# A change to a kernel

A Trainium2 kernel in raw Bass. Each change is traced through the code before it is run; then its result is given, and at the end why.

## The inputs

From the reference program:

~~~python
kernel_name = 'mk_vit_tower_d2_tok_img256_r4_6ba091'
~~~

The reference program's inputs, by name, type and shape:

~~~text
x: float32 [64, 3, 224, 224]
L0_tok_W: float32 [64, 768]
L0_tok_b: float32 [64]
L0_attn_Wq: float32 [512, 64]
L0_attn_Wk: float32 [64, 64]
L0_attn_Wv: float32 [64, 64]
L0_attn_Wo: float32 [64, 512]
L0_ffn_Wg: float32 [8, 64]
L0_ffn_bg: float32 [8]
L0_ffn_W1: float32 [8, 256, 64]
L0_ffn_b1: float32 [8, 256]
L0_ffn_W2: float32 [8, 64, 256]
L0_ffn_b2: float32 [8, 64]
L1_attn_ln1_g: float32 [64]
L1_attn_ln1_b: float32 [64]
L1_attn_Wx: float32 [64, 256]
L1_attn_bx: float32 [256]
L1_attn_Wq: float32 [32, 4]
L1_attn_Wk: float32 [32, 4]
L1_attn_Wv: float32 [32, 32]
L1_attn_Wo: float32 [256, 64]
L1_attn_bo: float32 [64]
L1_attn_ln2_g: float32 [64]
L1_attn_ln2_b: float32 [64]
L1_attn_W1: float32 [64, 256]
L1_attn_b1: float32 [256]
L1_attn_W2: float32 [256, 64]
L1_attn_b2: float32 [64]
L1_ffn_attention_mask: float32 [8, 1, 1, 1024]
L1_ffn_wr: float32 [64, 1]
L1_ffn_br: float32 [1]
L1_ffn_w1: float32 [64, 256]
L1_ffn_b1: float32 [256]
L1_ffn_w2: float32 [256, 64]
L1_ffn_b2: float32 [64]
~~~

## The kernel

This version passes the check below. Parts that the changes do not touch are left out, as marked.

~~~python
from contextlib import ExitStack
import numpy as np
import concourse.bass as bass
from concourse import mybir
F32 = mybir.dt.float32
F32R = mybir.dt.float32r
ALU = mybir.AluOpType
ACT = mybir.ActivationFunctionType
AX_X = mybir.AxisListType.X
C = 64
PATCH = 16
SIDE = 14
TOK = SIDE * SIDE
CH = TOK // 2
G = 4
PAIR = 2 * TOK
IMG_ROW = 64
HALF_PX = PATCH // 2
QUADS = 8
HEADS = 8
EXPERTS = 8
EP = EXPERTS // 2
HCH = 2 * EXPERTS
LH, LR, LD = 8, 4, 32
# ... lines 25 to 28 left out
LN = {"a": 3, "m": 4, "3": 3, "4": 3, "5": 3, "6": 3}
# ... lines 30 to 35 stand in the diff
    if isinstance(value, int) and value <= 0:
        return
    eng.wait_ge(sem, value)
def wait_apart(eng, waits, sem, value):
    at_least(eng, sem, value)
    if not isinstance(value, int):
        eng.sem_inc(waits, 1)
class Links:
    def __init__(self, eng, sem, j, n):
        self.eng, self.sem, self.base, self.n, self.k = eng, sem, j * n, n, 0
    def mark(self, ins):
        self.k += 1
        ins.then_inc(self.sem, 1)
    def wait(self):
        self.eng.wait_ge(self.sem, self.base + self.k)
    def link(self, ins):
        self.mark(ins)
# ... lines 53 to 60 stand in the diff
    NP = B // 2
    with ExitStack() as ctx:
# ... lines 63 to 66 left out
        bank = [ctx.enter_context(nc.psum_tensor(f"bank{i}", [128, 512], F32)) for i in range(8)]
        v_dram = nc.dram_tensor("v_scratch", (NP, 2, C, TOK), F32, kind="Internal").ap()
        ctx_dram = nc.dram_tensor("ctx_scratch", (NP, 2, TOK, HEADS * C), F32, kind="Internal").ap()
        ident = sb("ident", [128, 128])
# ... lines 71 to 76 left out
        half = sb("half", [CH, G])
# ... lines 78 to 82 left out
        w1_hi = sb("w1_hi", [128, HCH, 128], F32R)
        w1_lo = sb("w1_lo", [128, HCH, 128], F32R)
        w2_t = sb("w2_t", [128, EP, 2, 128])
        wqk_hi, wqk_lo = sb("wqk_hi", [128, 64], F32R), sb("wqk_lo", [128, 64], F32R)
        wxa = sb("wxa", [128, 2, C + 1])
        wx_dup = sb("wx_dup", [128, 2, 2 * C])
        bdq, bdk = sb("bdq", [128, 2, 32]), sb("bdk", [128, 2, 32])
        bdv = sb("bdv", [128, 128])
        vt = sb("vt", [128, 2, C + 1])
        u_w = sb("u_w", [C + 1, LH, C])
        q_bias = sb("q_bias", [CH, 32])
        k_bias = sb("k_bias", [32, 1])
        m1_hi, m1_lo = sb("m1_hi", [128, 256], F32R), sb("m1_lo", [128, 256], F32R)
        f1_hi, f1_lo = sb("f1_hi", [128, 256], F32R), sb("f1_lo", [128, 256], F32R)
        m1_bias = sb("m1_bias", [128, 2])
        wr_hi, wr_lo = sb("wr_hi", [128, CH], F32R), sb("wr_lo", [128, CH], F32R)
        m2_w, f2_w = sb("m2_w", [128, 2, C]), sb("f2_w", [128, 2, C])
        tok_b = sb("tok_b", [128, 1])
        g1_dup, g2_dup = sb("g1_dup", [128, 1]), sb("g2_dup", [128, 1])
        g1_aug = sb("g1_aug", [C + 1, 1])
        ln1b, ln2b = sb("ln1b", [C, 1]), sb("ln2b", [C, 1])
        bx_c = sb("bx_c", [128, 2])
        mb1_c, fb1_c = sb("mb1_c", [128, 2]), sb("fb1_c", [128, 2])
# ... lines 106 to 108 left out
        bo_b, mb2_b, fb2_b = sb("bo_b", [CH, C]), sb("mb2_b", [CH, C]), sb("fb2_b", [CH, C])
        br_b = sb("br_b", [CH, 1])
        wk_dup = sb("wk_dup", [C, 128])
        wv_n, wg_n = sb("wv_n", [C, 2 * C]), sb("wg_n", [EXPERTS, 2 * C])
        wx_n = sb("wx_n", [C, 256])
        wo1_n = sb("wo1_n", [128, 2, C])
        q1_n, k1_n, v1_n = sb("q1_n", [128, LR]), sb("k1_n", [128, LR]), sb("v1_n", [128, LD])
        m1_n, f1_n = sb("m1_n", [128, 256]), sb("f1_n", [128, 256])
        wr_n = sb("wr_n", [128, 1])
        h = sb("h", [CH, NP, G, C])
        x_sb = sb("x_sb", [128, SIDE, SIDE * PATCH])
# ... lines 120 to 136 left out
        prob_t = [sb(f"prob_t{c}", [128, 2 * HEADS * CH]) for c in range(2)]
        ctx_sb = [sb(f"ctx_sb{c}", [CH, HEADS * C]) for c in range(2)]
# ... lines 139 to 146 stand in the diff
        gs = sb("gs", [CH, G, EXPERTS])
# ... lines 148 to 157 left out
        x_m, x_l1, x_l2, x_l3 = (x_parts[:, k * PAIR:(k + 1) * PAIR] for k in range(4))
        turned = prob_t[0][0:CH, 0:3 * G * 2 * C].rearrange("p (k g d c) -> p k g d c", k=3, g=G, d=2)
        y_m, y_2, x4 = (turned[:, k] for k in range(3))
        tie_w = prob_t[1][0:CH, 0:G * TOK].rearrange("p (g t) -> p g t", g=G)
        w_b = prob_t[1][0:CH, G * TOK:G * TOK + PAIR]
        base3 = prob_t[1][0:CH, G * TOK + PAIR:G * TOK + PAIR + G * C].rearrange("p (g c) -> p g c", g=G)
        fx, h4, o_t, o_sb = (ctx_sb[k // 2][:, :].rearrange("p (k g c) -> p k g c", k=2, g=G)[:, k % 2] for k in range(4))
        hid2, hid3 = (ctx_r[0][m][:, :, :].rearrange("p (k m) t -> p k (m t)", k=2) for m in range(2))
# ... lines 166 to 179 left out
        w_i = sb("w_i", [CH, G])
        rank_w = sb("rank_w", [CH, G])
        w_sel = sb("w_sel", [CH, G])
        S = {}
# ... lines 184 to 190 stand in the diff
             "v_written v_ld0 v_ld1 g_ready g_kept scores_ready max_ready exp_done pt_ready pt_dve pt_act "
             "pv_ready pv_kept back_ready ctx_norm ctx_wr0 ctx_wr1 ctx_ld00 ctx_ld01 ctx_ld10 ctx_ld11 wo_ready wo_sum wo_turned wo_added recip_done")
        sems("sp_waits pe_waits dve_waits")
        sems("xm_t xm_hi xm_split gate_ready gate_link gate_exp comb_ready comb_stored cb_ready cb_stored ff1_ready "
# ... lines 195 to 197 left out
        sems("l2_xt l2_hi l2_split l2_ff l2_gelu l2_out l2_h4 l2_base")
        sems("l3_xt l3_hi l3_split l3_w l3_wb l3_wi l3_wis l3_rank l3_ff l3_gelu l3_out l3_t l3_mul l3_fin l3_base "
             "l3_stored")
        v_ld = (S["v_ld0"], S["v_ld1"])
        x_ld = (S["x_ld0"], S["x_ld1"])
# ... lines 203 to 209 stand in the diff
        def g_cols(g):
            c, m = g // 2, g % 2
            return slice(m * TOK + c * CH, m * TOK + (c + 1) * CH)
# ... lines 213 to 217 left out
        def free_slot(eng, kind, j, k):
            s = slot_of(kind, j, k) - 2
            while s >= -len(SLOTS):
                n, what = s // len(SLOTS), SLOTS[s % len(SLOTS)]
                before = n + (what[0] == "g")
                if 0 <= before < NP:
                    if what[0] == "g":
                        eng.wait_ge(S["g_kept"], 4 * before + 2 * int(what[1]) + 2)
                    else:
# ... lines 227 to 249 stand in the diff
                L.append((f1_n[k * C:(k + 1) * C, :], a["L1_ffn_w1"]))
                L.append((wr_n[k * C:(k + 1) * C, :], a["L1_ffn_wr"]))
# ... lines 252 to 269 left out
            L.append((fb1_c[:, :], a["L1_ffn_b1"].rearrange("(k p) -> p k", k=2)))
            L.append((f2_w[:, :, :], a["L1_ffn_w2"].rearrange("(k p) o -> p k o", k=2)))
# ... lines 272 to 292 stand in the diff
                sp.dma_start(ctx_dram[j, m, c * CH:(c + 1) * CH, :], ctx_sb[c][:, :]).then_inc(ctx_wr[c], 16)
            def read_ctx(j, m):
                for c in range(2):
                    wait_apart(sp, S["sp_waits"], ctx_wr[c], 16 * (2 * j + m + 1))
                at_least(sp, S["wo_ready"], j - 1)
                src = ctx_dram[j, m].rearrange("s n -> (s n)").rearrange("(k p t) -> p k t", k=4, t=TOK)
# ... lines 299 to 302 left out
            def read_v(j, m):
                wait_apart(sp, S["sp_waits"], S["v_written"], 16 * (j + 1))
                wait_apart(sp, S["sp_waits"], S["pv_ready"], 4 * j - 2 + 2 * m)
                src = v_dram[j, m].rearrange("o s -> (o s)").rearrange("(k p d) -> p k d", k=2, d=C)
                sp.dma_start(v_tok[:, m, :, :], src).then_inc(v_ld[m], 16)
            def body1(i, live):
                def at(lag, step, *args):
                    if live(lag):
                        step(i - lag, *args)
                at(4, write_ctx, 3)
                at(3, write_ctx, 0)
                at(3, read_v, 1)
# ... lines 315 to 323 stand in the diff
            for j in range(0, NP):
                sp.wait_ge(S["l3_fin"], j + 1)
                for c in range(2):
                    dst = out.rearrange("(j m) (c p) d -> j c p m d", m=2, c=2)[j, c]
                    sp.dma_start(dst, o_sb[:, 2 * c:2 * c + 2, :]).then_inc(S["l3_stored"], 16)
            sp.wait_ge(S["l3_stored"], 32 * NP)
        @block.gpsimd
        def _(pool):
# ... lines 332 to 355 left out
            def norm_apply(j, n):
                tt = nc.gpsimd.tensor_tensor
                scale = rstd[n][:, :].unsqueeze(2).to_broadcast([CH, G, C])
                pool.wait_ge(S[f"pow_{n}"], POW[n] * j + 2)
                if n == "3":
                    at_least(pool, S["l1_x3b"], j)
                    at_least(pool, S["ln_4"], LN["4"] * j)
                    dst = x3
                else:
                    at_least(pool, S["ln_m"], LN["m"] * j)
                    dst = centred
                tt(dst[:, :, :], h[:, j], mv[n][:, :, 0:1].to_broadcast([CH, G, C]),
                   ALU.subtract).then_inc(S[f"pow_{n}"], 1)
                pool.wait_ge(S[f"pow_{n}"], POW[n] * j + 3)
                if n == "3":
                    tt(x3[:, :, :], x3[:, :, :], scale, ALU.mult).then_inc(S["ln_3"], 1)
# ... lines 372 to 377 stand in the diff
                pool.wait_ge(S["l3_base"], j + 1)
                at_least(pool, S["l3_stored"], 32 * j)
                nc.gpsimd.tensor_tensor(o_sb[:, :, :], o_t[:, :, :], base3[:, :, :], ALU.add).then_inc(S["l3_fin"], 1)
            pool.wait_ge(S["consts_ready"], 14)
            def spread_x(j, k):
                m, half = k // 2, k % 2
                pool.wait_ge(x_ld[m], 48 * (j + 1))
                if k == 0:
# ... lines 386 to 393 stand in the diff
                def at(lag, step, *args):
                    if live(lag):
                        step(i - lag, *args)
                at(1, rstd_pow, "a")
                at(0, spread_x, 0)
# ... lines 399 to 405 stand in the diff
                if ep > 1:
                    pool.wait_ge(S["prod_sum"], 3 * j + ep - 1)
                nc.gpsimd.tensor_tensor(prod[:, 0, :], prod[:, 0, :], prod[:, ep, :],
                                        ALU.add).then_inc(S["prod_sum"], 1)
# ... lines 410 to 434 left out
                def at(lag, step, *args):
                    if live(lag):
                        step(i - lag, *args)
# ... lines 438 to 454 left out
        def _(pe):
            pe.wait_ge(S["w_first"], 16 * N_FIRST)
            pe.wait_ge(S["consts_ready"], 14)
            def begin(name, *needs):
                at_least(pe, S["setup_done"], idx[name] - 7)
                for n in needs:
                    pe.wait_ge(S["setup_done"], idx[n] + 1)
            def done(ins):
                ins.then_inc(S["setup_mm"], 1)
            def mm(o, l, r, start=True, stop=True):
                return nc.tensor.matmul(o, l, r, start=start, stop=stop)
            def flat(t):
                return t[:, :, :, :].rearrange("p g k c -> p g (k c)")
# ... lines 468 to 481 left out
            begin("wo")
            for k in range(4):
# ... lines 484 to 544 stand in the diff
            def tok_part(j, q0, q1):
                if q0 == 0:
                    pe.wait_ge(S["x_spread"], 4 * (j + 1))
# ... lines 548 to 561 left out
            def turn_norm(y, o, ln, j, ready):
                pe.wait_ge(S[ln], LN[ln[3:]] * (j + 1))
                for g in range(G):
                    last = nc.tensor.transpose(o[:, g_cols(g)], y[:, g, 0:2 * C], ident[0:CH, 0:CH])
                last.then_inc(S[ready], 1)
# ... lines 567 to 641 left out
            def body1(i, live):
                def at(lag, step, *args):
                    if live(lag):
                        step(i - lag, *args)
# ... lines 646 to 687 left out
                at(2, weigh_v, 1)
# ... lines 689 to 695 stand in the diff
                    o = bank[4][0:CH, PAIR + g * EXPERTS:PAIR + (g + 1) * EXPERTS]
                    mm(o, x_m[:, g_cols(g)], wg_hi[:, :], start=True, stop=False)
# ... lines 698 to 704 left out
            def spread_gate(j, ep):
                if ep == 0:
                    pe.wait_ge(S["comb_stored"], j + 1)
                else:
                    pe.wait_ge(S["cb_stored"], EP * j + ep)
                mm(bank[4][:, 0:PAIR], pick_r[:, ep, :], comb_t[:, :]).then_inc(S["cb_ready"], 1)
            def ff1(j, u):
                for q in (2 * u, 2 * u + 1):
# ... lines 713 to 719 stand in the diff
                    at_least(pe, S["moe_added"], j)
                at_least(pe, S["prod_done"], EP * j + ep - 1)
# ... lines 722 to 778 left out
            def mlp_in(j, k, b, start, ready, gelu, hi, lo, x):
                if k == 0:
                    pe.wait_ge(S[start], j + 1)
                else:
                    pe.wait_ge(S[gelu], 2 * j + 1)
                mm2(bank[b][:, 0:PAIR], hi[:, k * 128:(k + 1) * 128], lo[:, k * 128:(k + 1) * 128],
                    x[:, :]).then_inc(S[ready], 1)
            def mlp_out(j, b, gelu, hid_t, w, ready):
                pe.wait_ge(S[gelu], 2 * j + 2)
                for g in range(G):
                    for k in range(2):
                        last = mm(bank[b][0:CH, g * C:(g + 1) * C], hid_t[:, k, g_cols(g)], w[:, k, :],
                                  start=(k == 0), stop=(k == 1))
# ... lines 792 to 802 stand in the diff
                turn_norm(flat(y_m), bank[4], "ln_m", j, "xm_t")
# ... lines 804 to 806 left out
            def turn_l2(j):
                at_least(pe, S["l2_h4"], j)
# ... lines 809 to 815 stand in the diff
            def l2_in(j, k):
                mlp_in(j, k, 6, "l2_split", "l2_ff", "l2_gelu", m1_hi, m1_lo, x_l2)
# ... lines 818 to 826 stand in the diff
                        step(i - lag, *args)
# ... lines 828 to 831 left out
# ... lines 832 to 837 stand in the diff
# ... lines 838 to 840 left out
# ... lines 841 to 849 stand in the diff
# ... lines 850 to 862 left out
# ... lines 863 to 877 stand in the diff
                nc.scalar.activation(dst[:, :], bank[b][:, 0:PAIR], ACT.Copy).then_inc(S[hi], 1)
# ... lines 879 to 916 left out
            def body1(i, live):
                def at(lag, step, *args):
                    if live(lag):
                        step(i - lag, *args)
                at(3, exps, 1, 2)
                at(3, exps, 1, 3)
                at(3, exps, 2, 0)
                at(3, store_probs, 1, 1)
                at(3, exps, 2, 1)
                at(2, store_xt)
                at(3, exps, 2, 2)
                at(3, exps, 2, 3)
                at(3, store_probs, 1, 3)
                at(2, store_g, 0)
                at(2, store_g, 1)
                at(3, store_probs, 2, 1)
                at(3, exps, 3, 0)
                at(3, exps, 3, 1)
                at(2, store_g, 2)
                at(2, store_g, 3)
                at(3, store_probs, 2, 3)
                at(3, store_probs, 3, 1)
                at(3, exps, 3, 2)
                at(3, exps, 3, 3)
                at(2, exps, 0, 0)
                at(2, exps, 0, 1)
                at(3, store_probs, 3, 3)
                at(5, store_h1)
                at(2, exps, 0, 2)
                at(2, store_probs, 0, 1)
                at(2, exps, 0, 3)
                at(2, exps, 1, 0)
# ... lines 949 to 961 stand in the diff
                at_least(act, S["cb_ready"], EP * j)
                nc.scalar.activation(comb_t[:, :], bank[4][0:C, 0:PAIR], ACT.Copy).then_inc(S["comb_stored"], 1)
            def store_gate(j, ep):
                act.wait_ge(S["cb_ready"], EP * j + ep + 1)
# ... lines 966 to 984 left out
# ... lines 985 to 991 stand in the diff
                if k == 0:
                    at_least(act, S[out_sem], j)
                nc.scalar.activation(hid_t[:, k, :], bank[b][:, 0:PAIR], func,
                                     bias=bias[:, k:k + 1]).then_inc(S[done], 1)
# ... lines 996 to 1002 stand in the diff
                hi_part(j, x_l1, 5, "l1_xt", "l1_hi", "l1_q", j)
# ... lines 1004 to 1010 stand in the diff
                        step(i - lag, *args)
# ... lines 1012 to 1033 left out
                at(0, relu, 5)
# ... lines 1035 to 1040 stand in the diff
                at(0, store_gate, 1)
# ... lines 1042 to 1047 left out
        def _(dve):
            V = nc.vector
# ... lines 1050 to 1056 stand in the diff
            zero.mark(V.memset(comb2[:], 0.0))
            zero.mark(V.memset(n3[:, :, 2 * C:2 * C + 1], 1.0))
            zero.mark(V.memset(g1_aug[C:C + 1, :], 1.0))
            zero.wait()
# ... lines 1061 to 1063 left out
            def start(name):
                dve.wait_ge(S["setup_mm"], idx[name] + 1)
            def finish(ins):
                ins.then_inc(S["setup_done"], 1)
            def split(hi, lo, src, scalar):
                zero.link(V.tensor_scalar(hi, src, scalar, None, ALU.mult))
                return V.scalar_tensor_tensor(out=lo, in0=src, scalar=scalar, in1=hi.bitcast(F32), op0=ALU.mult,
                                              op1=ALU.subtract)
# ... lines 1072 to 1097 left out
            for b in range(2):
# ... lines 1099 to 1142 stand in the diff
                    wait_apart(dve, S["dve_waits"], S[f"ln_{n}"], LN[n] * j)
# ... lines 1144 to 1161 left out
            def lo_part(j, dst, b, hi, split_sem):
                dve.wait_ge(S[hi], j + 1)
                tt(dst[C:128, :], bank[b][C:128, 0:PAIR], dst[C:128, :].bitcast(F32),
                   ALU.subtract).then_inc(S[split_sem], 1)
# ... lines 1166 to 1213 left out
            def body1(i, live):
                def at(lag, step, *args):
                    if live(lag):
                        step(i - lag, *args)
# ... lines 1218 to 1253 left out
                at(2, neg_max, 3, 0)
# ... lines 1255 to 1261 stand in the diff
                if ep == 0:
                    at_least(dve, S["moe_ready"], j)
                V.scalar_tensor_tensor(out=prod[:, ep, :], in0=bank[2 + ep % 2][:, 0:PAIR], scalar=b2_c[:, ep:ep + 1],
                                       in1=comb_b[:, ep, :], op0=ALU.add, op1=ALU.mult).then_inc(S["prod_done"], 1)
# ... lines 1266 to 1321 left out
            def store(j, dst, src, ready, done, free=None):
                dve.wait_ge(S[ready], j + 1)
                if free:
                    at_least(dve, S[free], j)
                V.tensor_copy(dst, src).then_inc(S[done], 1)
# ... lines 1327 to 1346 left out
            def tokens(b):
                return bank[b][0:CH, 0:256].rearrange("p (g c) -> p g c", g=G)
# ... lines 1349 to 1354 left out
            def store_qm(j):
                store(j, q_t[:, :, :], bank[5][0:C, 0:TOK].rearrange("p (c t) -> p c t", c=2), "l1_m", "l1_qts",
                      "l1_attn")
# ... lines 1358 to 1364 stand in the diff
                at_least(dve, S["l2_base"], 2 * j)
                at_least(dve, S["ln_5"], LN["5"] * j)
                tt(fx[:, :, :], tokens(5), x3b[:, :, :], ALU.add).then_inc(S["l1_fx"], 1)
            def add_h4(j):
# ... lines 1369 to 1371 left out
                tt(h4[:, :, :], tokens(6), base2[:, :, :], ALU.add).then_inc(S["l2_h4"], 1)
# ... lines 1373 to 1379 stand in the diff
                    ln_stats(n, j, lambda g: h[:, j, g, :], "wo_added", j + 1)
# ... lines 1381 to 1398 left out
            def lo_l1(j):
                lo_part(j, x_l1, 5, "l1_hi", "l1_split")
# ... lines 1401 to 1407 stand in the diff
                        step(i - lag, *args)
# ... lines 1409 to 1412 left out
                at(2, weigh, 2)
# ... lines 1414 to 1425 stand in the diff
                at(3, store_m)
# ... lines 1427 to 1437 left out
                at(4, norm_apply, "6")
# ... lines 1439 to 1445 stand in the diff
        "L1_attn_ln2_b", "L1_attn_W1", "L1_attn_b1", "L1_attn_W2", "L1_attn_b2", "L1_ffn_attention_mask", "L1_ffn_wr",
# ... lines 1447 to 1466 left out
~~~

## The check

Each version is built for the chip and then run in the instruction-level simulator with its race detector on. The run must end, and the outputs must be finite and agree with the reference within bounds. A version can fail by a data race, a semaphore race, a deadlock, NaN or inf, wrong values, a read of memory that it has not written, or a refusal by the build. The simulator fills memory that was never written with NaN and refuses most reads of bytes that still belong to an earlier tile. The race detector takes semaphore waits and drains, with what follows from them, as order. Queue order serves between TensorE's matmuls and transposes, except in the row-tile case below; on another engine it does not order a compute instruction's write after an earlier compute instruction's read, whatever the distance. It also counts as data races, when nothing orders them, two engines on one PSUM bank and 32-partition quadrant, reads included; two matmuls from different row tiles of one tiling mode into one bank and quadrant; and two Pool instructions in which different Q7 cores both read or both write the same 16 partitions, the cores being counted from each operand's start partition. A wait on an engine's compute instruction covers its earlier compute instructions. Most reads of SBUF or PSUM bytes last written under another tensor's name are refused, padding included.

## Change 1, to the kernel above

~~~diff
--- before.py
+++ after.py
@@ -30,6 +30,7 @@
 POW = {n: 3 if n in POOL_NORMS else 2 for n in LN}
 DEPTH1 = 5
 WO_AFTER = 3
+FF1_BANK = (1, 7)
 KEPT = 5
 DEPTH = 5
 def at_least(eng, sem, value):
@@ -53,8 +54,8 @@
         self.wait()
     def end(self):
         assert self.k == self.n, (self.k, self.n)
-def run_lagged(eng, pairs, depth, body):
-    for i in range(pairs + depth):
+def run_lagged(eng, pairs, depth, body, first=0, end=None):
+    for i in range(first, pairs + depth if end is None else end):
         body(i, lambda lag, i=i: 0 <= i - lag < pairs)
 def vit_tower(nc, a, out):
     B = a["x"].shape[0]
@@ -139,8 +140,10 @@
         ctx_r = [[sb(f"ctx_r{b}{m}", [128, 4, TOK]) for m in range(2)] for b in range(2)]
         hid = sb("hid", [128, 2, 4, PAIR])
         x_px = hid[:, :, :, :].rearrange("p a b t -> p (a b t)").rearrange("p (m q t) -> p m q t", m=2, q=HALF_PX)
-        w1_n = hid[:, :, :, :].rearrange("p a b t -> p (a b t)")[:, 0:HCH * 2 * C].rearrange("p (q c) -> p q c", q=HCH)
-        w2_n = prob_t[1][:, 0:EP * 256].rearrange("p (q n) -> p q n", q=EP)
+        spare = [ctx_r[k // 2][k % 2][:, :, :].rearrange("p k t -> p (k t)") for k in range(4)]
+        w1_in = [spare[k][:, 0:n * 128].rearrange("p (q c) -> p q c", q=n) for k, n in enumerate((6, 6, 4))]
+        w2_in = (spare[3][:, 0:3 * 256].rearrange("p (q n) -> p q n", q=3),
+                 spare[2][:, 512:512 + 256].rearrange("p (q n) -> p q n", q=1))
         wtok_n = prob[0][0:C, 0:3 * PATCH * PATCH]
         wq_n = prob[1][0:C, 0:2 * HEADS * C].rearrange("p (n c) -> p n c", n=HEADS)
         wo_n = prob_t[0][0:C, 0:512]
@@ -184,7 +187,7 @@
         def sems(names):
             for n in names.split():
                 S[n] = sem(n)
-        sems("w_first w_loaded consts_ready zeroed setup_mm setup_done setup_link")
+        sems("w_first w_ffn w_loaded consts_ready zeroed setup_mm setup_done setup_link")
         for n in NORMS:
             sems(f"ln_{n} pow_{n}")
         sems("x_ld0 x_ld1 x_spread tok_ready tok_stored h0_ready xt_ready xt_stored v_ready v_stored "
@@ -203,7 +206,7 @@
         ctx_wr, ctx_ld = (S["ctx_wr0"], S["ctx_wr1"]), ((S["ctx_ld00"], S["ctx_ld01"]), (S["ctx_ld10"], S["ctx_ld11"]))
         GATE_LINKS, KLINKS, QLINKS = 12, 3, 6
         SETUP = ["tok0", "tok1", "a0", "a1", "wv", "wo", "wg", "w1_0", "w1_1", "w1_2", "w1_3", "w2_0", "w2_1",
-                 "wx", "bfull", "wqk", "qb", "kb", "vt", "u0", "u1", "u2", "u3", "b1m"]
+                 "wx", "bfull", "wqk", "qb", "kb", "vt", "u", "b1m"]
         idx = {n: k for k, n in enumerate(SETUP)}
         def sbank(name):
             return bank[idx[name] % 8]
@@ -227,23 +230,33 @@
                         eng.wait_ge(S["exp_done"], 16 * before + 2 * int(what[1]) + 2)
                     return
                 s -= 2
-        N_FIRST = 13
-        def weight_loads():
-            col = lambda v: v.rearrange("(p a) -> p a", a=1)
-            L = []
-            L.append((wtok_n, a["L0_tok_W"]))
+        def col(v):
+            return v.rearrange("(p a) -> p a", a=1)
+        def first_loads():
+            L = [(wtok_n, a["L0_tok_W"])]
             for k in range(2):
                 w = slice(k * C, (k + 1) * C)
                 L.append((wq_n[:, :, w], a["L0_attn_Wq"].rearrange("(n o) c -> o n c", n=HEADS)))
+                L.append((wk_dup[:, k * C:(k + 1) * C], a["L0_attn_Wk"]))
                 L.append((wv_n[:, w], a["L0_attn_Wv"]))
+                L.append((tok_b[k * C:(k + 1) * C, :], col(a["L0_tok_b"])))
+            L.append((wo_n, a["L0_attn_Wo"]))
+            return L
+        def expert_loads():
+            L = []
+            for k in range(2):
+                w = slice(k * C, (k + 1) * C)
+                w1 = a["L0_ffn_W1"].rearrange("e (k p) c -> p (e k) c", k=2)
+                for n in range(3):
+                    L.append((w1_in[n][:, :, w], w1[:, 6 * n:min(6 * n + 6, HCH)]))
                 L.append((wg_n[:, w], a["L0_ffn_Wg"]))
-                L.append((w1_n[:, :, w], a["L0_ffn_W1"].rearrange("e (k p) c -> p (e k) c", k=2)))
-                L.append((wk_dup[:, k * C:(k + 1) * C], a["L0_attn_Wk"]))
-            L.append((wo_n, a["L0_attn_Wo"]))
-            L.append((w2_n, a["L0_ffn_W2"].rearrange("(q r) d n -> (r d) q n", r=2)))
-            assert len(L) == N_FIRST
+            w2 = a["L0_ffn_W2"].rearrange("(q r) d n -> (r d) q n", r=2)
+            L.append((w2_in[0], w2[:, 0:3]))
+            L.append((w2_in[1], w2[:, 3:4]))
+            return L
+        def late_loads():
+            L = []
             for k in range(2):
-                L.append((tok_b[k * C:(k + 1) * C, :], col(a["L0_tok_b"])))
                 L.append((g1_dup[k * C:(k + 1) * C, :], col(a["L1_attn_ln1_g"])))
                 L.append((g2_dup[k * C:(k + 1) * C, :], col(a["L1_attn_ln2_g"])))
                 L.append((m1_n[k * C:(k + 1) * C, :], a["L1_attn_W1"]))
@@ -272,21 +285,26 @@
             L.append((fb2_b[:, :], a["L1_ffn_b2"].partition_broadcast(CH)))
             L.append((br_b[:, :], a["L1_ffn_br"].partition_broadcast(CH)))
             return L
-        N_LOADS = len(weight_loads())
+        N_FIRST, N_FFN, N_LATE = len(first_loads()), len(expert_loads()), len(late_loads())
+        def load_x(eng, j, m):
+            for ch in range(3):
+                p = IMG_ROW * m + PATCH * ch
+                src = a["x"].rearrange("(j m) c (r q) w -> j m c q r w", m=2, q=PATCH)[j, m, ch]
+                eng.dma_start(x_sb[p:p + PATCH, :, :], src).then_inc(x_ld[m], 16)
+        def load_weights(eng, k):
+            for n, loads in (("w_first", first_loads()), ("w_ffn", expert_loads()), ("w_loaded", late_loads())):
+                for dst, src in loads[k::2]:
+                    eng.dma_start(dst, src).then_inc(S[n], 16)
         block = ctx.enter_context(nc.Block())
         @block.sync
         def _(sp):
+            load_x(sp, 0, 0)
             with nc.allow_non_contiguous_dma(reason="bias vectors, a few kB in all"):
-                for k, (dst, src) in enumerate(weight_loads()):
-                    if k % 2 == 0:
-                        sp.dma_start(dst, src).then_inc(S["w_first" if k < N_FIRST else "w_loaded"], 16)
-            sp.wait_ge(S["zeroed"], 2)
-            def load_x(j, m):
-                at_least(sp, S["x_spread"], 4 * j - 2 + 2 * m if j else 0)
-                for ch in range(3):
-                    p = IMG_ROW * m + PATCH * ch
-                    src = a["x"].rearrange("(j m) c (r q) w -> j m c q r w", m=2, q=PATCH)[j, m, ch]
-                    sp.dma_start(x_sb[p:p + PATCH, :, :], src).then_inc(x_ld[m], 16)
+                load_weights(sp, 0)
+            def next_x(j, m):
+                if j > 0:
+                    sp.wait_ge(S["x_spread"], 4 * j - 2 + 2 * m)
+                    load_x(sp, j, m)
             def write_ctx(j, u):
                 m, c = u // 2, u % 2
                 wait_apart(sp, S["sp_waits"], S["ctx_norm"], 4 * j + u + 1)
@@ -315,9 +333,9 @@
                 at(2, write_v)
                 at(2, read_v, 0)
                 at(4, read_ctx, 1)
-                at(0, load_x, 0)
+                at(0, next_x, 0)
                 at(3, write_ctx, 1)
-                at(0, load_x, 1)
+                at(0, next_x, 1)
                 at(3, read_ctx, 0)
                 at(3, write_ctx, 2)
             run_lagged(sp, NP, DEPTH1, body1)
@@ -372,6 +390,8 @@
                 else:
                     at_least(pool, S["xm_t"], j)
                     for k in range(2):
+                        if j == 0 and k == 0:
+                            pool.wait_ge(S["pv_ready"], 4 * NP - 1)
                         tt(y_m[:, :, k, :], centred[:, :, :], scale, ALU.mult).then_inc(S["ln_m"], 1)
             def finish_pair(j):
                 pool.wait_ge(S["l3_mul"], j + 1)
@@ -386,8 +406,8 @@
                     at_least(pool, S["tok_ready"], j)
                     at_least(pool, S["ln_a"], LN["a"] * j)
                 at_least(pool, S["x_spread"], 4 * j + k)
-                src = x_sb[IMG_ROW * m:IMG_ROW * (m + 1), :, :].rearrange("p r (c q) -> p r c q", q=PATCH)
-                dst = x_px[IMG_ROW * half:IMG_ROW * (half + 1), m, :, :].rearrange("p q (r c) -> p r c q", r=SIDE)
+                src = x_sb[IMG_ROW * m:IMG_ROW * m + 48, :, :].rearrange("p r (c q) -> p r c q", q=PATCH)
+                dst = x_px[IMG_ROW * half:IMG_ROW * half + 48, m, :, :].rearrange("p q (r c) -> p r c q", r=SIDE)
                 nc.gpsimd.tensor_copy(dst, src[:, :, :, HALF_PX * half:HALF_PX * (half + 1)])\
                     .then_inc(S["x_spread"], 1)
             def body1(i, live):
@@ -399,7 +419,7 @@
                 at(0, spread_x, 1)
                 at(0, spread_x, 2)
                 at(0, spread_x, 3)
-            pool.wait_ge(S["setup_done"], idx["w1_3"] + 1)
+            pool.wait_ge(S["zeroed"], 2)
             run_lagged(pool, NP, DEPTH1, body1)
             def sum_experts(j, ep):
                 pool.wait_ge(S["prod_done"], EP * j + ep + 1)
@@ -484,61 +504,23 @@
                 last = nc.tensor.transpose(sbank("wo")[:, k * C:(k + 1) * C], wo_n[:, k * 128:(k + 1) * 128],
                                            ident[0:C, 0:C])
             done(last)
+            pe.wait_ge(S["w_ffn"], 16 * N_FFN)
             begin("wg")
             done(nc.tensor.transpose(sbank("wg")[:, 0:EXPERTS], wg_n[:, :], ident[0:EXPERTS, 0:EXPERTS]))
             for b in range(4):
                 begin(f"w1_{b}")
                 for k in range(4):
                     last = nc.tensor.transpose(sbank(f"w1_{b}")[:, k * 128:(k + 1) * 128],
-                                               w1_n[:, 4 * b + k, :], ident[:, :])
+                                               w1_in[(4 * b + k) // 6][:, (4 * b + k) % 6, :], ident[:, :])
                 done(last)
             for b in range(2):
                 begin(f"w2_{b}")
                 for k in range(4):
                     ep, hc = 2 * b + k // 2, k % 2
                     last = nc.tensor.transpose(sbank(f"w2_{b}")[:, k * 128:(k + 1) * 128],
-                                               w2_n[:, ep, hc * 128:(hc + 1) * 128], ident[:, :])
+                                               w2_in[ep // 3][:, ep % 3, hc * 128:(hc + 1) * 128], ident[:, :])
                 done(last)
-            pe.wait_ge(S["w_loaded"], 16 * (N_LOADS - N_FIRST))
-            begin("wx")
-            for k in range(2):
-                last = nc.tensor.transpose(sbank("wx")[:, k * C:(k + 1) * C], wx_n[:, k * 128:(k + 1) * 128],
-                                           ident[0:C, 0:C])
-            done(last)
-            begin("bfull")
-            for k in range(2):
-                last = mm(sbank("bfull")[:, k:k + 1], wx_n[:, k * 128:(k + 1) * 128], ln1b[:, :])
-            done(last)
-            begin("wqk", "wx", "bfull")
-            for t, bd in enumerate((bdq, bdk)):
-                for k in range(2):
-                    last = mm(sbank("wqk")[:, t * 32:(t + 1) * 32], wx_dup[:, k, :], bd[:, k, :],
-                              start=(k == 0), stop=(k == 1))
-            done(last)
-            begin("qb")
-            for k in range(2):
-                last = mm(sbank("qb")[0:CH, 0:32], wxa[:, k, C:C + 1].to_broadcast([128, CH]), bdq[:, k, :],
-                          start=(k == 0), stop=(k == 1))
-            done(last)
-            begin("kb")
-            for k in range(2):
-                last = mm(sbank("kb")[0:32, 0:1], bdk[:, k, :], wxa[:, k, C:C + 1], start=(k == 0), stop=(k == 1))
-            done(last)
-            begin("vt")
-            for k in range(2):
-                last = mm(sbank("vt")[:, k * (C + 1):(k + 1) * (C + 1)], bdv[:, :], wxa[:, k, :])
-            done(last)
-            for i in range(4):
-                begin(f"u{i}", "vt")
-                r = slice(LD * i, LD * (i + 1))
-                for k in range(2):
-                    last = mm(sbank(f"u{i}")[0:C + 1, k * C:(k + 1) * C], vt[r, k, :], wo1_n[r, k, :])
-                done(last)
-            begin("b1m")
-            for k in range(2):
-                last = mm(sbank("b1m")[:, k:k + 1], m1_n[0:C, k * 128:(k + 1) * 128], ln2b[:, :])
-            done(last)
-            pe.wait_ge(S["setup_done"], len(SETUP) + 1)
+            pe.wait_ge(S["setup_done"], idx["w2_1"] + 1)
             def mm2(o, hi, lo, x):
                 mm(o, hi, x, start=True, stop=False)
                 return mm(o, lo, x, start=False, stop=True)
@@ -689,7 +671,46 @@
                 at(2, turn_probs, 2, 2)
                 at(2, turn_probs, 2, 3)
                 at(1, g_mm, 1)
-            run_lagged(pe, NP, DEPTH1, body1)
+            run_lagged(pe, NP, DEPTH1, body1, 0, NP + DEPTH1 - 2)
+            def first_of(*needs):
+                for n in needs:
+                    pe.wait_ge(S["setup_done"], idx[n] + 1)
+            def setup_wx():
+                pe.wait_ge(S["w_loaded"], 16 * N_LATE)
+                for k in range(2):
+                    last = nc.tensor.transpose(bank[5][:, k * C:(k + 1) * C], wx_n[:, k * 128:(k + 1) * 128],
+                                               ident[0:C, 0:C])
+                done(last)
+                for k in range(2):
+                    last = mm(bank[6][:, k:k + 1], wx_n[:, k * 128:(k + 1) * 128], ln1b[:, :])
+                done(last)
+            def setup_qkv():
+                first_of("wx", "bfull")
+                for t, bd in enumerate((bdq, bdk)):
+                    for k in range(2):
+                        last = mm(bank[5][:, t * 32:(t + 1) * 32], wx_dup[:, k, :], bd[:, k, :],
+                                  start=(k == 0), stop=(k == 1))
+                done(last)
+                for k in range(2):
+                    last = mm(bank[6][0:CH, 0:32], wxa[:, k, C:C + 1].to_broadcast([128, CH]), bdq[:, k, :],
+                              start=(k == 0), stop=(k == 1))
+                done(last)
+                for k in range(2):
+                    last = mm(bank[2][0:32, 0:1], bdk[:, k, :], wxa[:, k, C:C + 1], start=(k == 0), stop=(k == 1))
+                done(last)
+                for k in range(2):
+                    last = mm(bank[3][:, k * (C + 1):(k + 1) * (C + 1)], bdv[:, :], wxa[:, k, :])
+                done(last)
+            def setup_u():
+                first_of("wqk", "qb", "kb", "vt")
+                for i in range(4):
+                    r = slice(LD * i, LD * (i + 1))
+                    for k in range(2):
+                        last = mm(bank[5][0:C + 1, (2 * i + k) * C:(2 * i + k + 1) * C], vt[r, k, :], wo1_n[r, k, :])
+                done(last)
+                for k in range(2):
+                    last = mm(bank[6][:, k:k + 1], m1_n[0:C, k * 128:(k + 1) * 128], ln2b[:, :])
+                done(last)
             def gate_mm(j):
                 pe.wait_ge(S["xm_split"], j + 1)
                 for g in range(G):
@@ -713,7 +734,7 @@
                     if q == 0:
                         pe.wait_ge(S["xm_split"], j + 1)
                     at_least(pe, S["relu_done"], HCH * j + q - 1)
-                    mm2(bank[q % 2][:, 0:PAIR], w1_hi[:, q, :], w1_lo[:, q, :], x_m[:, :]).then_inc(S["ff1_ready"], 1)
+                    mm2(bank[FF1_BANK[q % 2]][:, 0:PAIR], w1_hi[:, q, :], w1_lo[:, q, :], x_m[:, :]).then_inc(S["ff1_ready"], 1)
             def ff2(j, ep):
                 pe.wait_ge(S["relu_done"], HCH * j + 4 * ep + 4)
                 if ep == 0:
@@ -792,11 +813,11 @@
                 last.then_inc(S[ready], 1)
             def l3_w(j):
                 pe.wait_ge(S["l3_split"], j + 1)
-                mm2(bank[7][0:CH, 0:PAIR], wr_hi[:, :], wr_lo[:, :], x_l3[:, :]).then_inc(S["l3_w"], 1)
+                mm2(bank[0][0:CH, 0:PAIR], wr_hi[:, :], wr_lo[:, :], x_l3[:, :]).then_inc(S["l3_w"], 1)
             def l3_wi(j):
                 wait_apart(pe, S["pe_waits"], S["l3_wb"], j + 1)
                 for g in range(G):
-                    last = nc.tensor.transpose(bank[7][0:CH, 400 + g:401 + g], w_b[0:1, g_cols(g)], ident[0:1, 0:1])
+                    last = nc.tensor.transpose(bank[0][0:CH, 400 + g:401 + g], w_b[0:1, g_cols(g)], ident[0:1, 0:1])
                 last.then_inc(S["l3_wi"], 1)
             def turn_xm(j):
                 at_least(pe, S["cb_stored"], EP * j)
@@ -809,7 +830,7 @@
                 turn_norm(flat(y_2), bank[6], "ln_5", j, "l2_xt")
             def turn_l3(j):
                 at_least(pe, S["l3_t"], j)
-                turn_norm(flat(x4), bank[7], "ln_6", j, "l3_xt")
+                turn_norm(flat(x4), bank[0], "ln_6", j, "l3_xt")
             def l1_qm(j):
                 l1_qt(j)
                 l1_m(j)
@@ -818,9 +839,9 @@
             def l2_out(j):
                 mlp_out(j, 6, "l2_gelu", hid2, m2_w, "l2_out")
             def l3_in(j, k):
-                mlp_in(j, k, 7, "l3_wis", "l3_ff", "l3_gelu", f1_hi, f1_lo, x_l3)
+                mlp_in(j, k, 0, "l3_wis", "l3_ff", "l3_gelu", f1_hi, f1_lo, x_l3)
             def l3_out(j):
-                mlp_out(j, 7, "l3_gelu", hid3, f2_w, "l3_out")
+                mlp_out(j, 0, "l3_gelu", hid3, f2_w, "l3_out")
             def body2(i, live):
                 def at(lag, step, *args):
                     if live(lag):
@@ -832,6 +853,8 @@
                 at(5, l3_w)
                 at(4, l2_in, 1)
                 at(1, ff1, 0)
+                if i == 1:
+                    setup_wx()
                 at(3, l1_g)
                 at(2, moe_out)
                 at(5, l3_wi)
@@ -841,9 +864,15 @@
                 at(1, ff1, 2)
                 at(5, l3_in, 0)
                 at(1, turn_gate)
+                if i == 1:
+                    setup_qkv()
                 at(3, l1_mt)
                 at(1, ff1, 3)
+                if i == 1:
+                    body1(NP + DEPTH1 - 1, lambda lag: lag == DEPTH1)
                 at(1, spread_gate, 0)
+                if i == 1:
+                    setup_u()
                 at(3, l1_attn)
                 at(1, ff2, 0)
                 at(1, ff1, 4)
@@ -863,15 +892,22 @@
                 at(1, ff1, 7)
                 at(0, turn_xm)
                 at(4, turn_l3)
+            pe.wait_ge(S["exp_done"], 16 * NP)
+            run_lagged(pe, NP, DEPTH, body2, 0, 1)
+            run_lagged(pe, NP, DEPTH1, body1, NP + DEPTH1 - 2, NP + DEPTH1 - 1)
+            pe.wait_ge(S["pt_dve"], 8 * NP)
+            pe.wait_ge(S["pt_act"], 8 * NP)
+            pe.wait_ge(S["ctx_norm"], 4 * NP)
+            run_lagged(pe, NP, DEPTH, body2, 1, 2)
             pe.wait_ge(S["wo_added"], NP)
-            run_lagged(pe, NP, DEPTH, body2)
+            first_of("u", "b1m")
+            run_lagged(pe, NP, DEPTH, body2, 2, NP + DEPTH)
         @block.scalar
         def _(act):
+            load_x(act, 0, 1)
             with nc.allow_non_contiguous_dma(reason="bias vectors, a few kB in all"):
-                for k, (dst, src) in enumerate(weight_loads()):
-                    if k % 2 == 1:
-                        act.dma_start(dst, src).then_inc(S["w_first" if k < N_FIRST else "w_loaded"], 16)
-            act.wait_ge(S["w_loaded"], 16 * (N_LOADS - N_FIRST))
+                load_weights(act, 1)
+            act.wait_ge(S["w_first"], 16 * N_FIRST)
             def hi_part(j, dst, b, ready, hi, free, free_at):
                 act.wait_ge(S[ready], j + 1)
                 at_least(act, S[free], free_at)
@@ -949,13 +985,14 @@
                 at(1, store_tok)
                 at(2, exps, 1, 1)
                 at(2, store_probs, 0, 3)
-            run_lagged(act, NP, DEPTH1, body1)
+            run_lagged(act, NP, DEPTH1, body1, 0, NP + DEPTH1 - 1)
+            act.wait_ge(S["w_loaded"], 16 * N_LATE)
             def relu(j, q):
                 ep = q // 4
                 act.wait_ge(S["ff1_ready"], HCH * j + q + 1)
                 if q % 4 == 0:
                     at_least(act, S["ff2_ready"], EP * j + ep - 1)
-                nc.scalar.activation(hid[:, ep % 2, q % 4, :], bank[q % 2][:, 0:PAIR], ACT.Relu,
+                nc.scalar.activation(hid[:, ep % 2, q % 4, :], bank[FF1_BANK[q % 2]][:, 0:PAIR], ACT.Relu,
                                      bias=b1_c[:, q:q + 1]).then_inc(S["relu_done"], 1)
             def store_comb(j):
                 act.wait_ge(S["comb_ready"], j + 1)
@@ -985,7 +1022,7 @@
             def router_bias(j):
                 act.wait_ge(S["l3_w"], j + 1)
                 at_least(act, S["l3_rank"], 5 * j)
-                nc.scalar.activation(w_b[:, :], bank[7][0:CH, 0:PAIR], ACT.Identity,
+                nc.scalar.activation(w_b[:, :], bank[0][0:CH, 0:PAIR], ACT.Identity,
                                      bias=br_b[:, :]).then_inc(S["l3_wb"], 1)
             def gelu(j, k, b, ff, done, hid_t, bias, func, out_sem):
                 act.wait_ge(S[ff], 2 * j + k + 1)
@@ -996,7 +1033,7 @@
             def l2_gelu(j, k):
                 gelu(j, k, 6, "l2_ff", "l2_gelu", hid2, m1_bias, ACT.Gelu, "l2_out")
             def l3_gelu(j, k):
-                gelu(j, k, 7, "l3_ff", "l3_gelu", hid3, fb1_c, ACT.Gelu_apprx_tanh, "l3_out")
+                gelu(j, k, 0, "l3_ff", "l3_gelu", hid3, fb1_c, ACT.Gelu_apprx_tanh, "l3_out")
             def hi_xm(j):
                 hi_part(j, x_m, 4, "xm_t", "xm_hi", "ff1_ready", HCH * j)
             def hi_l1(j):
@@ -1004,7 +1041,7 @@
             def hi_l2(j):
                 hi_part(j, x_l2, 6, "l2_xt", "l2_hi", "l2_ff", 2 * j)
             def hi_l3(j):
-                hi_part(j, x_l3, 7, "l3_xt", "l3_hi", "l3_ff", 2 * j)
+                hi_part(j, x_l3, 0, "l3_xt", "l3_hi", "l3_ff", 2 * j)
             def body2(i, live):
                 def at(lag, step, *args):
                     if live(lag):
@@ -1035,6 +1072,8 @@
                 at(0, store_comb)
                 at(0, relu, 6)
                 at(0, relu, 7)
+                if i == 0:
+                    body1(NP + DEPTH1 - 1, lambda lag: lag == DEPTH1)
                 at(0, store_gate, 0)
                 at(4, l3_gelu, 0)
                 at(0, relu, 8)
@@ -1050,7 +1089,7 @@
             def tt(o, x, y, op):
                 return V.tensor_tensor(o, x, y, op)
             for m in range(2):
-                V.memset(x_sb[IMG_ROW * m + 32:IMG_ROW * (m + 1), :, :], 0.0).then_inc(S["zeroed"], 1)
+                V.memset(hid[IMG_ROW * m + 32:IMG_ROW * (m + 1), :, :, :], 0.0).then_inc(S["zeroed"], 1)
             zero = Links(dve, S["setup_link"], 0, 0)
             for t in (w_tok[:], bdq[:], bdk[:], bdv[:], m_bd[:]):
                 zero.mark(V.memset(t, 0.0))
@@ -1099,44 +1138,48 @@
                 start(f"w2_{b}")
                 finish(V.tensor_copy(w2_t[:, 2 * b:2 * b + 2, :, :].rearrange("p q k n -> p (q k n)"),
                                      sbank(f"w2_{b}")[:, :]))
-            dve.wait_ge(S["w_loaded"], 16 * (N_LOADS - N_FIRST))
-            for i in range(4):
-                r = slice(LD * i, LD * (i + 1))
-                for k in range(2):
-                    n = 4 * k + i
-                    zero.mark(V.tensor_copy(bdq[r, k, n * LR:(n + 1) * LR], q1_n[r, :]))
-                    zero.mark(V.tensor_copy(bdk[r, k, n * LR:(n + 1) * LR], k1_n[r, :]))
-                zero.mark(V.tensor_copy(bdv[r, r], v1_n[r, :]))
-            zero.wait()
-            start("wx")
-            wx_t = sbank("wx")[:, 0:2 * C].rearrange("p (k c) -> p k c", k=2)
-            zero.mark(V.tensor_copy(wx_dup[:, :, 0:C], wx_t))
-            zero.mark(V.tensor_copy(wx_dup[:, :, C:2 * C], wx_t))
-            finish(V.tensor_copy(wxa[:, :, 0:C], wx_t))
-            start("bfull")
-            finish(tt(wxa[:, :, C], sbank("bfull")[:, 0:2], bx_c[:, :], ALU.add))
-            start("wqk")
-            finish(split(wqk_hi[:, :], wqk_lo[:, :], sbank("wqk")[:, 0:64], g1_dup[:, 0:1]))
-            start("qb")
-            finish(V.tensor_copy(q_bias[:, :], sbank("qb")[0:CH, 0:32]))
-            start("kb")
-            finish(V.tensor_copy(k_bias[:, :], sbank("kb")[0:32, 0:1]))
-            start("vt")
-            finish(V.tensor_copy(vt[:, :, :], sbank("vt")[:, 0:2 * (C + 1)].rearrange("p (k c) -> p k c", k=2)))
-            for i in range(4):
-                start(f"u{i}")
-                finish(V.tensor_scalar(u_w[:, i::4, :],
-                                       sbank(f"u{i}")[0:C + 1, 0:2 * C].rearrange("p (k o) -> p k o", k=2),
-                                       g1_aug[:, 0:1], None, ALU.mult))
-            start("b1m")
-            zero.mark(tt(m1_bias[:, :], sbank("b1m")[:, 0:2], mb1_c[:, :], ALU.add))
-            split_m = split(m1_hi[:, :], m1_lo[:, :], m1_n[:, :], g2_dup[:, 0:1])
-            zero.mark(split_m)
-            zero.mark(split(f1_hi[:, :], f1_lo[:, :], f1_n[:, :], 1.0))
-            zero.link(V.tensor_copy(wr_hi[:, :], wr_n[:, 0:1].to_broadcast([128, CH])))
-            finish(tt(wr_lo[:, :], wr_n[:, 0:1].to_broadcast([128, CH]), wr_hi[:, :].bitcast(F32), ALU.subtract))
-            zero.wait()
-            V.engine_nop().then_inc(S["setup_done"], 1)
+            def setup_bd():
+                dve.wait_ge(S["w_loaded"], 16 * N_LATE)
+                for i in range(4):
+                    r = slice(LD * i, LD * (i + 1))
+                    for k in range(2):
+                        n = 4 * k + i
+                        zero.mark(V.tensor_copy(bdq[r, k, n * LR:(n + 1) * LR], q1_n[r, :]))
+                        zero.mark(V.tensor_copy(bdk[r, k, n * LR:(n + 1) * LR], k1_n[r, :]))
+                    zero.mark(V.tensor_copy(bdv[r, r], v1_n[r, :]))
+                zero.mark(split(m1_hi[:, :], m1_lo[:, :], m1_n[:, :], g2_dup[:, 0:1]))
+                zero.mark(split(f1_hi[:, :], f1_lo[:, :], f1_n[:, :], 1.0))
+                zero.link(V.tensor_copy(wr_hi[:, :], wr_n[:, 0:1].to_broadcast([128, CH])))
+                zero.mark(tt(wr_lo[:, :], wr_n[:, 0:1].to_broadcast([128, CH]), wr_hi[:, :].bitcast(F32), ALU.subtract))
+                zero.wait()
+            def setup_wx():
+                start("wx")
+                wx_t = bank[5][:, 0:2 * C].rearrange("p (k c) -> p k c", k=2)
+                zero.mark(V.tensor_copy(wx_dup[:, :, 0:C], wx_t))
+                zero.mark(V.tensor_copy(wx_dup[:, :, C:2 * C], wx_t))
+                finish(V.tensor_copy(wxa[:, :, 0:C], wx_t))
+                start("bfull")
+                finish(tt(wxa[:, :, C], bank[6][:, 0:2], bx_c[:, :], ALU.add))
+            def setup_qkv():
+                start("wqk")
+                finish(split(wqk_hi[:, :], wqk_lo[:, :], bank[5][:, 0:64], g1_dup[:, 0:1]))
+                start("qb")
+                finish(V.tensor_copy(q_bias[:, :], bank[6][0:CH, 0:32]))
+                start("kb")
+                finish(V.tensor_copy(k_bias[:, :], bank[2][0:32, 0:1]))
+                start("vt")
+                finish(V.tensor_copy(vt[:, :, :], bank[3][:, 0:2 * (C + 1)].rearrange("p (k c) -> p k c", k=2)))
+            def setup_u():
+                start("u")
+                for i in range(4):
+                    last = V.tensor_scalar(u_w[:, i::4, :],
+                                           bank[5][0:C + 1, 2 * i * C:2 * (i + 1) * C].rearrange("p (k o) -> p k o", k=2),
+                                           g1_aug[:, 0:1], None, ALU.mult)
+                    if i < 3:
+                        zero.mark(last)
+                finish(last)
+                start("b1m")
+                finish(tt(m1_bias[:, :], bank[6][:, 0:2], mb1_c[:, :], ALU.add))
             def ln_stats(n, j, src, ready, ready_at):
                 wait_apart(dve, S["dve_waits"], S[ready], ready_at)
                 if n in POOL_NORMS:
@@ -1255,7 +1298,8 @@
                 at(2, neg_max, 3, 1)
                 at(2, store_probs, 2, 0)
                 at(2, store_pv, 1)
-            run_lagged(dve, NP, DEPTH1, body1)
+            run_lagged(dve, NP, DEPTH1, body1, 0, NP + DEPTH1 - 2)
+            setup_bd()
             def weigh(j, ep):
                 dve.wait_ge(S["ff2_ready"], EP * j + ep + 1)
                 dve.wait_ge(S["cb_stored"], EP * j + ep + 1)
@@ -1358,7 +1402,7 @@
                 store(j, m_t[:, :, :, :].rearrange("p m n r -> p n m r"),
                       bank[5][0:C, 320:384].rearrange("p (n m r) -> p n m r", n=LH, m=2), "l1_m", "l1_ms", "l1_mt")
             def store_w_i(j):
-                store(j, w_i[:, :], bank[7][0:CH, 400:404], "l3_wi", "l3_wis")
+                store(j, w_i[:, :], bank[0][0:CH, 400:404], "l3_wi", "l3_wis")
             def add_fx(j):
                 dve.wait_ge(S["l1_attn"], j + 1)
                 dve.wait_ge(S["l1_x3b"], j + 1)
@@ -1373,7 +1417,7 @@
             def add_b2(j):
                 dve.wait_ge(S["l3_out"], j + 1)
                 at_least(dve, S["l3_fin"], j)
-                tt(o_t[:, :, :], tokens(7), fb2_b[:, :].unsqueeze(1).to_broadcast([CH, G, C]),
+                tt(o_t[:, :, :], tokens(0), fb2_b[:, :].unsqueeze(1).to_broadcast([CH, G, C]),
                    ALU.add).then_inc(S["l3_t"], 1)
             def norm_stats(j, n):
                 if n == "m":
@@ -1401,7 +1445,7 @@
             def lo_l2(j):
                 lo_part(j, x_l2, 6, "l2_hi", "l2_split")
             def lo_l3(j):
-                lo_part(j, x_l3, 7, "l3_hi", "l3_split")
+                lo_part(j, x_l3, 0, "l3_hi", "l3_split")
             def body2(i, live):
                 def at(lag, step, *args):
                     if live(lag):
@@ -1414,12 +1458,18 @@
                 at(3, store_k_t)
                 at(2, weigh, 3)
                 at(1, gate_scores)
+                if i == 1:
+                    setup_wx()
                 at(0, norm_stats, "m")
                 at(3, store_kx)
                 at(2, add_experts)
                 at(5, store_w_i)
                 at(2, norm_stats, "3")
                 at(1, gate_weights)
+                if i == 1:
+                    setup_qkv()
+                    body1(NP + DEPTH1 - 1, lambda lag: lag == DEPTH1)
+                    setup_u()
                 at(4, add_h4)
                 at(3, store_qm)
                 at(4, norm_stats, "6")
@@ -1439,7 +1489,9 @@
                 at(2, q_shift)
                 at(5, add_b2)
                 at(3, lo_l2)
-            run_lagged(dve, NP, DEPTH, body2)
+            run_lagged(dve, NP, DEPTH, body2, 0, 1)
+            run_lagged(dve, NP, DEPTH1, body1, NP + DEPTH1 - 2, NP + DEPTH1 - 1)
+            run_lagged(dve, NP, DEPTH, body2, 1, NP + DEPTH)
 _INS = ["x", "L0_tok_W", "L0_tok_b", "L0_attn_Wq", "L0_attn_Wk", "L0_attn_Wv", "L0_attn_Wo", "L0_ffn_Wg", "L0_ffn_bg",
         "L0_ffn_W1", "L0_ffn_b1", "L0_ffn_W2", "L0_ffn_b2", "L1_attn_ln1_g", "L1_attn_ln1_b", "L1_attn_Wx",
         "L1_attn_bx", "L1_attn_Wq", "L1_attn_Wk", "L1_attn_Wv", "L1_attn_Wo", "L1_attn_bo", "L1_attn_ln2_g",
~~~

### Trace

1. Hunks in order, no judgement.
- `FF1_BANK = (1, 7)`; `run_lagged` gains `first`, `end`.
- `w1_n` (on `hid`) and `w2_n` (on `prob_t[1]`) become `w1_in`, `w2_in` on `ctx_r`.
- New semaphore `w_ffn`; SETUP folds `u0..u3` into `u`.
- Loads split in three groups; `load_x` for pair 0 issued first, on SP and ACT.
- SP uses `next_x`, without the `zeroed` wait.
- Pool: `pv_ready` wait in norm m; `spread_x` copies 48 partitions; waits on `zeroed` instead of `w1_3`.
- PE: late setup becomes `setup_wx`, `setup_qkv`, `setup_u` on banks 5, 6, 2, 3; body1's tail is interleaved with body2; ff1 uses banks 1/7, l3 uses bank 0.
- ACT: waits for `w_first`, then `w_loaded` after most of body1; relu and l3 banks follow.
- DVE: memset of `hid` instead of `x_sb`; `setup_bd`, `setup_wx`, `setup_qkv`, `setup_u`; tail interleaved.

2. Staging sizes. A `ctx_r` row is 4 × 196 = 784 floats. `w1_in` takes 6·128 = 768, 768 and 512. `w2_in[0]` takes 3·256 = 768 in `spare[3]`, and `w2_in[1]` takes 512..767 of `spare[2]`, after the 512 of `w1_in[2]`. All fit and are disjoint. Index: b=3, k=3 gives 15, so `w1_in[2][:, 3]`; ep=3 gives `w2_in[1][:, 0]`. Both in range.

3. Are these bytes written before they are read? `pe.wait_ge(S["w_ffn"], 16 * N_FFN)` precedes wg, w1 and w2. N_FFN = 2·(3+1)+2 = 10, and the two queues share the list through `loads[k::2]`, so 160 is the total and only full completion meets it. The later overwrite by `read_ctx` follows `ctx_norm`, which depends on PE work after the transposes.

4. First loads: 1 + 2·4 + 1 = 10, holding wtok, wq, wk, wv, tok_b, wo. ACT now starts body1 on `w_first`, and `tok_b` is in that group. The body of `store_tok` is left out; no printed body1 step reads a late weight.

5. Zero padding. The copy for m=0, half=1 reads `x_sb` 0..47 and writes `x_px` 64..111. Rows 32..63 and 96..127 of `hid` were zeroed, so 48..63 and 112..127 stay zero. `x_sb` rows 48..63 are never written, but they are not read either. Pool waits `zeroed` ≥ 2 before the first copy, which orders the DVE memset before the Pool write of rows 32..47. PE reads after `x_spread`. Each spread waits for the previous one by `at_least(pool, S["x_spread"], 4 * j + k)`, so no Q7 question remains between spreads.

6. x load of later pairs: j=1, m=0 waits `x_spread` ≥ 2, the two reads of m=0 for pair 0; m=1 waits 4. Pair 0 needs no wait now that nothing memsets `x_sb`.

7. Setup counters. idx: w2_1 = 12, wx = 13, bfull = 14, wqk = 15, qb = 16, kb = 17, vt = 18, u = 19, b1m = 20. PE calls `done` in that order: 2 in setup_wx, 4 in setup_qkv, 2 in setup_u. DVE finishes 2, 4 and 2 likewise. `setup_mm` and `setup_done` both end at 21, and `first_of("u", "b1m")` asks for 20 and 21. No count is off. The old extra engine_nop is gone together with its `len(SETUP) + 1` wait.

8. The removed `begin` calls protected setup banks. In setup_qkv, banks 5 and 6 are rewritten after `first_of("wx", "bfull")`, so after DVE has read them. In setup_u, `first_of("wqk", "qb", "kb", "vt")` covers bank 5, bank 6 and the `vt` operand. Between engines the setup reads are ordered.

9. Within setup_u, is the reuse of one bank by PE itself ordered? The removed lines wrote `sbank(f"u{i}")[0:C + 1, ...]`, and with the old indices 19..22 those were banks 3, 4, 5, 6, one per i. The new lines write `bank[5][0:C + 1, (2 * i + k) * C:...]` for every i. Columns: i=0 gives 0..127, i=1 128..255, i=2 256..383, i=3 384..511. They are disjoint and fill exactly 2 KiB, so no value overlaps.

10. The operands are `vt[r, k, :]` and `wo1_n[r, k, :]` with `r = slice(32*i, 32*(i+1))`. So K = 32 and the operands start at partitions 0, 32, 64, 96. The Trainium skill on TensorE says the row position follows the operands' start partition, so these are four row tiles of one tiling mode. The output is partitions 0..64 each time, quadrants 0, 1 and 2 of bank 5.

11. Does queue order close it? The Trainium skill's PSUM page says two TensorE writes from different row tiles of one tiling mode into one bank × quadrant collide, and leaves the ordering to software. The check likewise excepts row tiles from TensorE queue order. Between i=0, k=1 and i=1, k=0 stands nothing: no `wait_ge`, no drain, and `done(last)` comes only after all eight matmuls. The `first_of` before the loop orders nothing inside it. The pair (i=0, i=1) is therefore unordered on bank 5, quadrants 0..2, and so are the other pairs. In the old code separate banks avoided this.

12. Is it reached? PE body2 calls `setup_u()` at i == 1, after `body1(NP + DEPTH1 - 1, ...)`. Up to there the visible order is PE turn_xm(0), PE body1 NP+3, then body2(1). ACT's body1 at NP+3 holds only lag 5 (`store_h1`), so its exps have ended and `exp_done` 16·NP is attainable. ACT runs its last body1 call after relu 6 and 7; PE issues ff1 3 (q = 6, 7) before its own. The placement matches. Some weigh_v and wo steps are left out, so a cycle there cannot be excluded fully, but no printed line shows one.

13. Other bank moves. ff1 and relu both use `FF1_BANK[q % 2]`; l3_w, l3_wi, turn_l3, mlp_in and mlp_out, router_bias, gelu, hi and lo, store_w_i and add_b2 all name bank 0. None is left on 7. The new Pool wait `4 * NP - 1` guards `y_m` over `prob_t[0]`; the weigh_v order is left out.

14. Weighing. Loads, staging, counters and bank renames hold on the printed lines. The four row tiles of `setup_u` into bank 5 are unordered on every schedule, and no printed line closes that. The forecast is a data race reported on bank 5 during setup_u. A hang in the interleaved tail is a smaller possibility.

Verdict before the run: it fails with a data race (chance of passing: 6 in 100).

### Result

The version failed with a data race.

~~~text
PsumBankConflict: PSUM bank conflict (core 0): PE WRITE(bank5) and the earlier PE WRITE(bank5) both use PSUM bank 5, partitions 0-31, and nothing orders them: the earlier instruction is PE instruction #5415 and engine PE is only synchronized with PE instructions through #5410. PSUM collision: two Tensor Engine matmuls from different row tiles (stationary operands at SBUF partitions 0 and 32, tiling mode 32x128) write the same PSUM bank quadrant (partitions 0-64 and 0-64) without ordering. The PE array runs different row tiles of one tiling mode concurrently; on trn2 this is NRT error 1004 (PSUM_COLLISION) at 4 or more fp32 columns per matmul and silently wrong sums at 1-2 columns.
Prior Instruction I-11699 :  PE Matmult out=[dt.float32@bank5_set+64:[[512, 65], [1, 64]]] in=[dt.float32@wo1_n_set+64:[[128, 32], [1, 64]], dt.float32@vt_set+65:[[130, 32], [1, 65]]] start_tensor_calc=True stop_tensor_calc=True tile_size=(32, 128) tile_position=(0, 0) 
Current Instruction I-11700 :  PE Matmult out=[dt.float32@bank5_set+128:[[512, 65], [1, 64]]] in=[dt.float32@wo1_n_set+4096:[[128, 32], [1, 64]], dt.float32@vt_set+4160:[[130, 32], [1, 65]]] start_tensor_calc=True stop_tensor_calc=True tile_size=(32, 128) tile_position=(32, 0) 
~~~

## Trying a fix

Steps 9 to 11 found it: I-11699 is i=0, k=1 at row tile 0 and I-11700 is i=1, k=0 at row tile 32, both in bank5. A repair must order successive i; waits on counted `setup_mm` steps do so without claiming another bank.

~~~diff
--- before.py
+++ after.py
@@ -207,5 +207,5 @@
         GATE_LINKS, KLINKS, QLINKS = 12, 3, 6
         SETUP = ["tok0", "tok1", "a0", "a1", "wv", "wo", "wg", "w1_0", "w1_1", "w1_2", "w1_3", "w2_0", "w2_1",
-                 "wx", "bfull", "wqk", "qb", "kb", "vt", "u", "b1m"]
+                 "wx", "bfull", "wqk", "qb", "kb", "vt", "u0", "u1", "u2", "u3", "b1m"]
         idx = {n: k for k, n in enumerate(SETUP)}
         def sbank(name):
@@ -705,8 +705,10 @@
                 first_of("wqk", "qb", "kb", "vt")
                 for i in range(4):
+                    if i > 0:
+                        pe.wait_ge(S["setup_mm"], idx["u0"] + i)
                     r = slice(LD * i, LD * (i + 1))
                     for k in range(2):
                         last = mm(bank[5][0:C + 1, (2 * i + k) * C:(2 * i + k + 1) * C], vt[r, k, :], wo1_n[r, k, :])
-                done(last)
+                    done(last)
                 for k in range(2):
                     last = mm(bank[6][:, k:k + 1], m1_n[0:C, k * 128:(k + 1) * 128], ln2b[:, :])
@@ -901,5 +903,5 @@
             run_lagged(pe, NP, DEPTH, body2, 1, 2)
             pe.wait_ge(S["wo_added"], NP)
-            first_of("u", "b1m")
+            first_of("u3", "b1m")
             run_lagged(pe, NP, DEPTH, body2, 2, NP + DEPTH)
         @block.scalar
@@ -1171,12 +1173,10 @@
                 finish(V.tensor_copy(vt[:, :, :], bank[3][:, 0:2 * (C + 1)].rearrange("p (k c) -> p k c", k=2)))
             def setup_u():
-                start("u")
+                start("u3")
                 for i in range(4):
                     last = V.tensor_scalar(u_w[:, i::4, :],
                                            bank[5][0:C + 1, 2 * i * C:2 * (i + 1) * C].rearrange("p (k o) -> p k o", k=2),
                                            g1_aug[:, 0:1], None, ALU.mult)
-                    if i < 3:
-                        zero.mark(last)
-                finish(last)
+                    finish(last)
                 start("b1m")
                 finish(tt(m1_bias[:, :], bank[6][:, 0:2], mb1_c[:, :], ALU.add))
~~~

Each later row tile waits for 20, 21 or 22 on `setup_mm`, reached when the previous one completes. DVE waits for `u3`, count 23, so it reads bank 5 only after all writes; `b1m` ends both counters at 24. No bank or semaphore is added, and PE waits only on its own earlier work. The main risk is another fault in the interleaved tail, which the first error hid; a pass is likelier than not. Chance of passing: 77 in 100.

The patched version passed the check.

The run confirms the fault and the repair in the simulator; the patched version was not run on a chip. The patch cures it: the added `setup_mm` waits separate successive row tiles while all four stay in bank 5. It gives up their overlap on the PE array, and it takes back the folding of `u0` to `u3` into one SETUP entry. Ordering successive `i` is not the only repair: a bank for each row tile, as before the change, would also keep the writes apart. The printed lines show no other place with this slip.

## Why change 1 failed

The deciding rule stands in the Trainium skill's PSUM page and in the check: different row tiles of one tiling mode may not write one PSUM bank and quadrant at once, and queue order does not separate them. Before the change, the same operands wrote banks 3, 4, 5 and 6, one for each row tile.

A chip would be harmed: the PSUM page measured error 1004 at four or more fp32 columns per matmul, and here there are 64. This kernel on a chip is not run.

The trace in hindsight. The real cause was reached. Steps 10 and 11 decided it and hold, with step 9 supplying the bank arithmetic. Steps 12 and 13 rested partly on left-out body1 lines, and the failing run alone left the rest of the interleaved tail open. The patched version keeps that tail, the staging and the bank moves, and passes, so in this check no second fault lay behind the first.

To carry over. When small matmuls write one PSUM bank, compare the start partitions of their operands: different row tiles of one tiling mode that write the same 32-partition quadrant of the bank need a wait or an explicit drain between them, or separate banks, even with disjoint columns on the same queue.
